# A change to a kernel

A Trainium2 kernel in raw Bass. Each change is traced through the code before it is run; then its result is given, and at the end why.

## The inputs

The reference program's inputs, by name, type and shape:

~~~text
x: float32 [4, 56, 56, 128]
L0_conv_ln1_w: float32 [128]
L0_conv_ln1_b: float32 [128]
L0_conv_w_qkv: float32 [128, 384]
L0_conv_b_qkv: float32 [384]
L0_conv_rpb: float32 [4, 49]
L0_conv_w_proj: float32 [128, 128]
L0_conv_b_proj: float32 [128]
L0_conv_ln2_w: float32 [128]
L0_conv_ln2_b: float32 [128]
L0_conv_w_fc1: float32 [128, 512]
L0_conv_b_fc1: float32 [512]
L0_conv_w_fc2: float32 [512, 128]
L0_conv_b_fc2: float32 [128]
L1_attn_Wq: float32 [128, 128]
L1_attn_bq: float32 [128]
L1_attn_Wk: float32 [128, 128]
L1_attn_bk: float32 [128]
L1_attn_Wv: float32 [128, 128]
L1_attn_bv: float32 [128]
L1_ffn_sigma: float32 [16]
L1_ffn_phi: float32 [4096, 16]
L1_ffn_M_u: float32 [4, 3, 128, 128]
L1_ffn_M_phi_plus: float32 [4, 16, 128, 128]
L1_ffn_M_phi_minus: float32 [4, 16, 128, 128]
L1_ffn_log_weights: float32 [4]
L1_ffn_gumbel: float32 [4]
~~~

## The kernel

This version passes the check below. Parts that the changes do not touch are left out, as marked.

~~~python
import concourse.bass as bass
from concourse import mybir
from concourse.alu_op_type import AluOpType as ALU
from contextlib import ExitStack
import numpy as np
F32 = mybir.dt.float32
BF16 = mybir.dt.bfloat16
I32 = mybir.dt.int32
ACT = mybir.ActivationFunctionType
NB, T, C, NH, HD = 4, 3136, 128, 4, 32
G = 98
NJ = 8
# ... lines 13 to 16 left out
FC, NCH, SLOTS = 28, 28, 784
TERMS = [(0, 0), (0, 1), (1, 0), (0, 2), (1, 1), (2, 0), (1, 2)]
KT = 16 * len(TERMS) + 6
NT = 49
LEAD = 9
# ... lines 22 to 29 left out
        self.buf, self.at = buf, 0
# ... lines 31 to 43 left out
def spread_steps(plan, at, *events):
    plan.setdefault(at, []).extend(events)
def order_ab():
    early, late = {}, {}
    for b in range(NB):
        for J in range(NJ):
# ... lines 50 to 58 left out
            if J == NJ - 1:
# ... lines 60 to 62 left out
                for i in range(NJ):
# ... lines 64 to 66 left out
                    if b == 0 and i % 4 == 3:
                        spread_steps(early, a1 + 4, ("x_again", i // 4))
    p = LEAD + NT * 3 + 1
    spread_steps(late, p, ("p_load", 0))
    spread_steps(late, p + 2, ("p_pick", 0))
    for c in range(5):
        spread_steps(late, p + 4 + 5 * c, ("p_mix", c))
        spread_steps(late, p + 7 + 5 * c, ("p_split", c))
    spread_steps(late, p + 30, ("p_root", 0))
# ... lines 76 to 81 stand in the diff
        n = u - LEAD
        if u == 3:
# ... lines 84 to 87 left out
        for lag, k in ((5, "out"), (4, "keep"), (3, "v_load")):
# ... lines 89 to 110 left out
def last_block(i):
    return min(NJ - 1, (8 * i + 10) // 7)
class Front:
    def __init__(self, nc, ctx, D, S, chains):
        self.D, self.S = D, S
        self.vc, self.gc = chains["dve"], chains["pool"]
        self.order = order_ab()
        self.banks = bank_table(self.order)
        sb = lambda name, shape, dt=F32: ctx.enter_context(nc.sbuf_tensor(name, shape, dt))
        self.psum = D["psum"]
        self.XR = sb("XR", [G, 3 * NJ, 512])
# ... lines 122 to 137 left out
        self.rs = z.part([NB * NJ, 4], G)
        self.nw = [z.part([4, 4], G) for _ in range(8)]
# ... lines 140 to 155 left out
        self.mp, self.mm, self.dif = (A[:, 1024 + 512 * i:1536 + 512 * i] for i in range(3))
        self.mo = [A[:, 2560 + 256 * i:2816 + 256 * i].bitcast(BF16) for i in range(2)]
        self.vp = [A[:, 784 * i:784 * i + 784].bitcast(BF16) for i in range(3)]
        self.vd = K0[0:G, 0:1792].rearrange("p (a x) -> p a x", a=8)
        self.ph = K0[0:G, 1792:2816].rearrange("p (a m k) -> p a m k", a=8, m=4)
# ... lines 161 to 166 stand in the diff
        return self.row(g).rearrange("j (m c) -> j m c", m=4)
    def bank(self, e, k, n, f=0):
# ... lines 169 to 176 left out
    def tensor(self, e):
        S = self.S
        po, pC = self.psum[6], self.psum[7]
        for k, n in self.order:
# ... lines 181 to 198 left out
            elif k == "scores":
                b, i, jx = n // NT, n // 7 % 7, n % 7
                if jx == 0:
                    e.wait_ge(S["spread"], n // 7 + 1)
                    e.wait_ge(S["k"], NJ * b + last_block(i) + 1)
                if n >= 2:
                    e.wait_ge(S["lmax"], n - 1)
# ... lines 206 to 219 left out
            elif k == "out":
# ... lines 221 to 225 left out
                vc, pt = self.VC[n % 4], self.PT[n % 3]
# ... lines 227 to 232 left out
            elif k == "m_proj":
                b, J = n // NJ, n % NJ
# ... lines 235 to 242 left out
            elif k == "m_turn":
                e.wait_ge(S["xnm"], n + 1)
                self.turn_rows(e, self.bank(e, k, n), self.XNm).then_inc(S["tm"], 1)
# ... lines 246 to 259 left out
            elif k == "m_cov":
                b, J = n // NJ, n % NJ
# ... lines 262 to 282 left out
            elif k == "a_apply":
                p = self.bank(e, k, n)
                e.wait_ge(S["xta"], n + 1)
                e.wait_ge(S["kvw"], 2 * (n // NJ) + 2)
                for m in range(4):
# ... lines 288 to 293 stand in the diff
                e.wait_ge(S["d_vd"], 16 * (n + 1))
                for a in range(8):
                    ins = e.matmul(p[:, 0:224], self.ph[:, a, :, :], self.vd[:, a, :], start=a == 0, stop=a == 7)
                ins.then_inc(S["vmul"], 1)
    def scalar(self, e):
        S, col = self.S, self.col
        for k, n in self.order:
# ... lines 301 to 318 left out
            elif k == "q_query":
                b, J = n // NJ, n % NJ
# ... lines 321 to 328 left out
            elif k == "q_key":
                b, J = n // NJ, n % NJ
                if J == 0 and b < 2:
                    e.wait_ge(S["kzero"], b + 1)
                if J == 0 and b >= 2:
                    e.wait_ge(S["scores"], NT * (b - 1))
# ... lines 335 to 375 left out
            elif k == "a_kv":
                e.wait_ge(S["cov"], NJ * n + NJ)
                if n:
                    e.wait_ge(S["addkv"], NJ * n)
                e.activation(self.kv[:, 0, :], self.psum[7][:, 0:128], ACT.Copy)
                e.activation(self.kv[:, 4, 0:1], self.psum[7][:, 128:129], ACT.Copy).then_inc(S["kvc"], 1)
            elif k == "a_turn":
# ... lines 383 to 386 left out
                e.activation(self.XTa[n % 2], p[:, 0:392], ACT.Copy).then_inc(S["xta"], 1)
            elif k == "p_pick":
                e.wait_ge(S["pz"], 1)
                e.activation(self.tm[:, 4:8], self.tm[:, 0:4], ACT.Exp, accum_out=self.tm[:, 17:18]).then_inc(S["pexp"], 1)
            elif k == "p_split":
                for par in range(2 if n < 4 else 1):
                    src, wide = (self.mp, self.dif)[par] if n < 4 else self.mm, 512 if n < 4 else 384
                    for i in range(3):
# ... lines 395 to 397 left out
                        else:
                            e.wait_ge(S["resid"], 2 * (2 * n + par) + i)
                        if t >= 2:
                            e.wait_ge(S[f"d_mo{t % 2}"], 16 * (t // 2))
                        e.activation(self.mo[t % 2][:, 0:wide], src[:, 0:wide], ACT.Copy).then_inc(S["cast"], 1)
            elif k == "p_root":
                for i in range(2):
                    if i == 0:
                        e.wait_ge(S["d_phi"], 16 * 12)
# ... lines 407 to 412 stand in the diff
                    e.wait_ge(S["root"], 2)
                else:
                    e.wait_ge(S["vcut"], n)
                p = self.psum[(0, 1, 5)[self.banks[k, n, 0][0]]]
                e.activation(self.vf, p[:, 0:224], ACT.Copy, scale=self.sg[:, 2:3]).then_inc(S["vf"], 1)
    def moments(self, v, k, g):
        ch, w = self.vc, self.nw[2 * k + g % 2]
        if g >= 2:
            v.wait_ge(self.S[f"rstd{k}"], g - 1)
        for m in range(4):
            ins = v.bn_stats(self.st[:, m, :], self.row(g)[:, 128 * m:128 * m + 128])
        ch.tick(ins)
# ... lines 425 to 433 left out
        v.tensor_scalar(self.rs[:, g, :].bitcast(I32), w[:, 1, :].bitcast(I32), -1, 0x5f3759df,
                        ALU.mult, ALU.add).then_inc(self.S[f"var{k}"], 1)
    def normed(self, v, g, x):
        for m in range(4):
            ins = v.tensor_scalar(x[:, m, 0:128], self.row(g)[:, 128 * m:128 * m + 128],
                                  self.mv[:, g, m, 0:1], self.rs[:, g, m:m + 1], ALU.subtract, ALU.mult)
        return ins
    def vector(self, v):
        S, ch = self.S, self.vc
        for k, n in self.order:
            if k == "setup" and n == 0:
                v.wait_ge(S["one0"], 1)
            elif k == "q_stats":
                if n < 24 and n % NJ == 0:
                    v.wait_ge(S[f"d_x{n // NJ}"], 16)
# ... lines 449 to 451 left out
            elif k == "q_value":
# ... lines 453 to 458 left out
                v.tensor_tensor(self.VS[n % 2].rearrange("j (m c) -> j m c", m=4), p[0:G, :].rearrange("j (m c) -> j m c", m=4),
                                self.rowb[0:G, 0:1, :].broadcast_to([G, 4, 128]), ALU.add).then_inc(S["v"], 1)
            elif k == "smax":
# ... lines 462 to 472 left out
                ins.then_inc(S["lmax"], 1)
# ... lines 474 to 519 left out
            elif k == "a_sum":
# ... lines 521 to 524 left out
                v.tensor_tensor(kv[:, 3, :], kv[:, 3, :], p[:, 0:128], ALU.add).then_inc(S["kvs"], 1)
# ... lines 526 to 532 left out
            elif k == "a_apply":
# ... lines 534 to 536 left out
                v.tensor_tensor(self.row(n), self.row(n), p[0:G, :], ALU.add).then_inc(S["t2"], 1)
                v.wait_ge(S["t2"], n + 1)
                self.moments(v, 3, n)
            elif k == "a_unorm":
# ... lines 541 to 543 left out
                self.normed(v, n, self.XNu[n % 2]).then_inc(S["xnu"], 1)
# ... lines 545 to 548 left out
            elif k == "p_split":
                for par in range(2 if n < 4 else 1):
                    src, wide = (self.mp, self.dif)[par] if n < 4 else self.mm, 512 if n < 4 else 384
                    for i in range(2):
                        t = 3 * (2 * n + par) + i
                        v.wait_ge(S["cast"], t + 1)
                        v.tensor_tensor(src[:, 0:wide], src[:, 0:wide], self.mo[t % 2][:, 0:wide], ALU.subtract).then_inc(S["resid"], 1)
            elif k == "p_root":
                sg = self.sg
                for i in range(2):
# ... lines 559 to 564 left out
                    ch.tick(v.tensor_tensor(sg[:, 3:4], sg[:, 3:4], s, ALU.mult))
                    v.wait_ge(ch.sem, ch.n)
# ... lines 567 to 572 stand in the diff
                    v.wait_ge(S["d_mo0"], 16 * 14)
                    v.wait_ge(S["d_mo1"], 16 * 13)
                v.wait_ge(S["vf"], n + 1)
                ch.tick(v.tensor_copy(self.vp[0][:, cs], self.vf))
                for i in (1, 2):
                    v.wait_ge(ch.sem, ch.n)
                    ch.tick(v.tensor_tensor(self.vf, self.vf, self.vp[i - 1][:, cs], ALU.subtract))
                    v.wait_ge(ch.sem, ch.n)
                    ins = v.tensor_copy(self.vp[i][:, cs], self.vf)
                    if i == 1:
                        ch.tick(ins)
                ins.then_inc(S["vcut"], 1)
    def pick(self, v):
        S, ch, w, lg, tm, mk = self.S, self.vc, self.D["wsel"], self.lg, self.tm, self.mk
        z, y, eq, h = tm[:, 0:4], tm[:, 4:8], tm[:, 8:12], tm[:, 12:16]
        v.wait_ge(S["d_pick"], 48)
        ch.tick(v.tensor_tensor(z, lg[:, 0:4], lg[:, 4:8], ALU.add))
        v.wait_ge(ch.sem, ch.n)
        ch.tick(v.reduce_max(tm[:, 16:17], z, mybir.AxisListType.X))
        v.wait_ge(ch.sem, ch.n)
        v.tensor_scalar(z, z, tm[:, 16:17], None, ALU.subtract).then_inc(S["pz"], 1)
        v.wait_ge(S["pexp"], 1)
        ch.tick(v.reciprocal(tm[:, 18:19], tm[:, 17:18]))
# ... lines 596 to 616 left out
    def mix(self, v, c):
        S, w = self.S, self.D["wsel"]
        for half, dst in enumerate((self.mp, self.mm) if c < 4 else (self.mm,)):
# ... lines 620 to 622 left out
            for i in range(4):
# ... lines 624 to 630 left out
                else:
                    ins = v.scalar_tensor_tensor(dst[:, 0:wide], self.ML[ld % 2][:, 0:wide], w[:, i:i + 1], dst[:, 0:wide],
                                                 ALU.mult, ALU.add)
                ins.then_inc(S["mixed"], 1)
        if c < 4:
            if c:
                v.wait_ge(S["cast"], 6 * c)
            v.wait_ge(S["mixed"], 10 * c + 8)
            v.tensor_tensor(self.dif, self.mp, self.mm, ALU.subtract).then_inc(S["mixed"], 1)
            v.wait_ge(S["mixed"], 10 * c + 9)
            v.tensor_tensor(self.mp, self.mp, self.mm, ALU.add).then_inc(S["mixed"], 1)
    def inverse_root(self, q, k, g):
        ch, w, y = self.gc, self.nw[2 * k + g % 2], self.rs[:, g, :]
        q.wait_ge(self.S[f"var{k}"], g + 1)
        for i in range(3):
            ch.tick(q.tensor_tensor(w[:, 2, :], y, y, ALU.mult))
            q.wait_ge(ch.sem, ch.n)
            ch.tick(q.tensor_tensor(w[:, 2, :], w[:, 2, :], w[:, 0, :], ALU.mult))
            q.wait_ge(ch.sem, ch.n)
            ch.tick(q.tensor_scalar(w[:, 2, :], w[:, 2, :], -0.5, 1.5, ALU.mult, ALU.add))
# ... lines 651 to 655 left out
        if k == 0:
            m_ = self.mv[:, g, :, 0]
            ch.tick(q.tensor_tensor(m_, m_, y, ALU.mult))
            q.wait_ge(ch.sem, ch.n)
            ins = q.tensor_scalar(m_, m_, -1.0, None, ALU.mult)
        ins.then_inc(self.S[f"rstd{k}"], 1)
    def gpsimd(self, q):
        S, ch = self.S, self.gc
        for k, n in self.order:
            if k == "setup" and n == 0:
                q.memset(self.biasN, BIG).then_inc(S["big"], 1)
                q.memset(self.XNc[:, :, 128:129], 1.0).then_inc(S["one0"], 1)
                q.memset(self.SB[0], 0.0).then_inc(S["zero"], 1)
# ... lines 669 to 685 left out
            elif k == "spread":
                b, i = n // 7, n % 7
                q.wait_ge(S["q"], NJ * b + (8 * i + 7) // 7 + 1 if i < 6 else NJ * b + NJ)
# ... lines 689 to 692 left out
                src = self.qT[b % 2].rearrange("c (r w) -> c r w", w=56)[:, 8 * i:8 * i + 8, :].rearrange(
# ... lines 694 to 703 left out
            elif k == "m_proj":
# ... lines 705 to 707 left out
                q.tensor_tensor(self.rows(n), self.rows(n), self.rowb[0:G, 1:2, :].broadcast_to([G, 4, 128]),
                                ALU.add).then_inc(S["addp"], 1)
                self.inverse_root(q, 1, n)
            elif k == "m_norm":
                q.wait_ge(S["xnm"], n + 1)
                q.tensor_tensor(self.rows(n), self.rows(n), self.rowb[0:G, 2:3, :].broadcast_to([G, 4, 128]),
                                ALU.add).then_inc(S["addf"], 1)
# ... lines 715 to 719 left out
            elif k == "a_norm":
                q.wait_ge(S["xna"], n + 1)
                q.wait_ge(S["kvw"], 2 * (n // NJ) + 2)
                q.tensor_tensor(self.rows(n), self.rows(n), self.kv[0:G, 4:5, :].broadcast_to([G, 4, 128]),
                                ALU.add).then_inc(S["addkv"], 1)
            elif k == "a_apply":
                self.inverse_root(q, 3, n)
            elif k == "p_load":
                q.wait_ge(S["scores"], 3 * NT)
                q.memset(self.sg, 1.0)
                q.memset(self.ph, 0.0).then_inc(S["pset"], 1)
# ... lines 731 to 736 stand in the diff
            "(J r) w c -> (J r w c)", r=7).rearrange("(J j x) -> j J x", J=NJ, j=G)[:, J0:J1, :])
    n_rest = 16 * (2 + 4 + 5 + 3 + 3)
    def setup(self, e, part):
        S, D, col = self.S, self.D, self.col
        zero = self.SB[0].rearrange("p a b -> p (a b)")
        biasD = D["biasD"]
        if part == 0:
            self.load_x(e, 0, 0, NJ).then_inc(S["d_x0"], 16)
# ... lines 745 to 751 left out
        elif part == 1:
            e.wait_ge(S["d_big"], 16)
            for h in range(NH):
                for qi in range(8):
                    dst = bass.AP(biasD.tensor, h * 12544 + qi * 1582, [[197, 8], [14, 7], [1, 7]])
                    src = bass.AP(D["rpb"].tensor, h * 49, [[0, 8], [7, 7], [1, 7]])
                    e.dma_start(dst, src).then_inc(S["d_rpb"], 16)
# ... lines 759 to 768 left out
        else:
            self.load_x(e, 1, 0, NJ).then_inc(S["d_x1"], 16)
# ... lines 771 to 781 left out
            self.load_x(e, 2, 0, NJ).then_inc(S["d_x2"], 16)
    def sync(self, e):
        S, D = self.S, self.D
        for k, n in self.order:
            if k == "setup":
                self.setup(e, n)
            elif k == "q_value":
                b, J = n // NJ, n % NJ
# ... lines 790 to 792 left out
            elif k == "v_load":
# ... lines 794 to 800 left out
                if n >= 4:
                    e.wait_ge(S["pv"], n - 3)
                for c in range(2):
                    e.dma_start(self.VC[n % 4][:, c, :], D["Vd"][b, 8 * i + 7 * c:8 * i + 7 * c + 7, 8 * jx:8 * jx + 14, :]
                                ).then_inc(S[f"d_vc{n % 4}"], 16)
# ... lines 806 to 812 stand in the diff
                e.dma_start(D["Un"][b, G * J:G * J + G, :].rearrange("j (m c) -> j m c", m=4),
                            self.XNu[n % 2][:, :, 0:128]).then_inc(S[f"d_un{n % 2}"], 16)
            elif k == "x_again":
                e.wait_ge(S["d_t2a" if n == 0 else "d_t2b"], 64)
                self.load_x(e, 3, 4 * n, 4 * n + 4).then_inc(S[f"d_x{3 + n}"], 16)
            elif k == "p_load":
                e.wait_ge(S["scores"], 3 * NT)
                e.dma_start(self.lg[:, 0:4], row_of(D["log_w"])).then_inc(S["d_pick"], 16)
                e.dma_start(self.lg[:, 4:8], row_of(D["gumbel"])).then_inc(S["d_pick"], 16)
                e.dma_start(self.mk, D["c_msk"].rearrange("(o i) j -> o i j", o=1).broadcast_to([128, 4, 8])).then_inc(S["d_pick"], 16)
                e.wait_ge(S["pset"], 1)
                for q in range(4):
                    e.dma_start(self.sg[32 * q:32 * q + 16, 0:1], col_of(D["sigma"])).then_inc(S["d_phi"], 16)
                phv = D["phi"][0:3136].rearrange("(a j m) k -> j a m k", j=G, m=4)
                for a in range(8):
                    e.dma_start(self.ph[:, a, :, 0:16], phv[:, a]).then_inc(S["d_phi"], 16)
            elif k == "p_mix":
                flat = lambda a: a.rearrange("k d e -> (k d e)").rearrange("(p x) -> p x", p=128)
                for half, M in enumerate((D["M_pp"], D["M_pm"]) if n < 4 else (D["M_u"],)):
                    for i in range(4):
# ... lines 833 to 838 left out
                        src = flat(M[i])[:, 512 * n:512 * n + 512] if n < 4 else flat(M[i])
                        e.dma_start(self.ML[ld % 2][:, 0:512 if n < 4 else 384], src).then_inc(S[f"d_ml{ld % 2}"], 16)
            elif k == "p_split":
                for par in range(2 if n < 4 else 1):
                    for i in range(3):
                        t = 3 * (2 * n + par) + i
                        e.wait_ge(S["cast"], t + 1)
                        if n < 4:
                            dst = D["Mbf"][par, i].rearrange("k x -> (k x)").rearrange("(p x) -> p x", p=128)[:, 512 * n:512 * n + 512]
# ... lines 848 to 853 stand in the diff
                e.dma_start(self.vd, D["c_vdft"][:, :, 224 * n:224 * n + 224]).then_inc(S["d_vd"], 16)
            elif k == "p_store":
                e.wait_ge(S["vcut"], 7)
                for i, (_, v) in enumerate(TERMS):
                    for q in range(4):
                        e.dma_start(D["VbD"][q % 2, 16 * i:16 * i + 16, :, 56 * (q // 2):56 * (q // 2) + 56],
                                    self.vp[v][32 * q:32 * q + 16, :].rearrange("k (c x) -> k c x", c=NCH)).then_inc(S["d_vb"], 16)
FRONT_SIGNALS = ("""
    big one0 zero kzero qbias bias spread scores lmax prob pn turn keep pv orow
    tq xnq xtq qmm q kmm k vmm v proj x1 addp xnm addf tm xtm fc1 hid fc2 x2 xnc cov
    kvc kv1 kvmm kvb kv2 kvsum kvs kvw xna ta xta app addkv t2 xnu
# ... lines 865 to 871 stand in the diff
        self.D, self.S, self.f = D, S, front
        XR, W = front.XR, front.W
        self.psum = D["psum"]
        self.F = XR[:, 8:24, :].rearrange("p a b -> p (a b)")[:, 0:6272].rearrange("p (c a x) -> p c a x", c=2, a=4)
        self.U = [v.rearrange("d (s m r) -> d s m r", m=4, r=2)
                  for v in (front.kP[1].rearrange("p a b -> p (a b)")[:, 0:3136], front.qT[1][:, :])]
        w = Carver(W)
        self.UA, self.UR, self.EV, self.OD = ([w.part([4, 256], G) for _ in range(2)] for _ in range(4))
        self.rev = D["rev"]
    def slot(self, i):
        return self.psum[(2, 3, 4, 6)[i % 4]]
    def wait_slot(self, e, i):
        if i >= 4:
            w, r = (i - 4) // 10, (i - 4) % 10
            if r < 2:
# ... lines 887 to 954 stand in the diff
        self.D, self.S, self.gc = D, S, chains["pool"]
        sb = lambda name, shape, dt=F32: ctx.enter_context(nc.sbuf_tensor(name, shape, dt))
        self.psum = D["psum"]
        self.M = D["zone"][:, :].bitcast(BF16)[0:KT].rearrange("p (a d e) -> p a e d", a=2, e=128)
        self.Gm = sb("Gm", [128, 2, 112, 128])
        self.V = [sb(f"V{i}", [KT, 2, 112], BF16) for i in range(2)]
        self.TW = [sb(f"TW{i}", [128, 3, FC]) for i in range(2)]
        self.UL = sb("UL", [128, NB, FC, 8])
# ... lines 963 to 967 left out
    def order():
        out = [("load", 0, 0)] + [("filter", 0, i) for i in range(32)]
        for s in range(2 * NCH):
            ch, par = s // 2, s % 2
# ... lines 972 to 989 left out
    def tensor(self, e):
        S = self.S
        e.wait_ge(S["zb"], 1)
        for k, s, i in self.order():
            ch, par = s // 2, s % 2
            if k == "filter":
                t = 32 * s + i
                if i == 0:
                    if s == 0:
                        e.wait_ge(S["d_m"], 16 * 18)
# ... lines 1000 to 1028 left out
    def evict_filter(self, e, s, i):
        src = self.psum[(32 * s + i) % 4].rearrange("d (e x) -> d x e", x=128)[:, 0:112, :]
# ... lines 1031 to 1036 left out
        ch = s // 2
# ... lines 1038 to 1043 left out
    def scalar(self, e):
        S = self.S
        for k, s, i in self.order():
            if k == "filter" and i % 2 == 0:
                dst, src = self.evict_filter(e, s, i)
                e.activation(dst, src, ACT.Copy).then_inc(S["gm_act"], 1)
            elif k == "sums" and s % 2 and i in (7, 13):
                dst, src = self.evict_sums(e, s, i // 4)
                e.activation(dst, src, ACT.Copy).then_inc(S["ys_act"], 1)
    def vector(self, v):
        S = self.S
        for k, s, i in self.order():
            if k == "filter" and i % 2:
                dst, src = self.evict_filter(v, s, i)
                v.tensor_copy(dst, src).then_inc(S["gm_dve"], 1)
            elif k == "sums" and s % 2 and i in (3, 11):
                dst, src = self.evict_sums(v, s, i // 4)
                v.tensor_copy(dst, src).then_inc(S["ys_dve"], 1)
    def gpsimd(self, q):
        S, ch = self.S, self.gc
        q.memset(self.zb[:, :], 0.0).then_inc(S["zb"], 1)
        for k, c, _ in self.order():
            if k != "load":
                continue
            u, u7, w, tmp = self.UL, self.U7[c % 2], self.TW[c % 2], self.tmp
# ... lines 1069 to 1093 left out
    def sync(self, e):
        S, D = self.S, self.D
        for k, c, _ in self.order():
            if k == "load":
                if c >= 2:
                    e.wait_ge(S["gmm"], 64 * (c - 1))
                    e.wait_ge(S["u7"], c - 1)
                e.dma_start(self.V[c % 2][:, :, :], D["VbD"][:, :, c, :].rearrange("a k x -> k a x")).then_inc(S[f"d_v{c % 2}"], 16)
                e.dma_start(self.TW[c % 2][:, :, :], D["c_tw"][:, FC * c:FC * c + FC].rearrange("(o a) s -> o a s", o=1
                            ).broadcast_to([128, 3, FC])).then_inc(S[f"d_tw{c % 2}"], 16)
                if c:
                    e.wait_ge(S["u7"], c)
                e.dma_start(self.UL.rearrange("d b s x -> d b (s x)"), D["Ud"][:, :, FC * 8 * c:FC * 8 * c + FC * 8]
                            ).then_inc(S["d_ul"], 16)
            elif k == "store":
                e.wait_ge(S["ys_act"], 2 * c + 2)
                e.wait_ge(S["ys_dve"], 2 * c + 2)
                for x in range(4):
                    e.dma_start(D["Yd"][FC * c:FC * c + FC].rearrange("(g s) r x -> s r g x", s=4)[x],
                                self.YS[32 * x:32 * x + 32, :, :]).then_inc(S["d_y"], 16)
            elif k == "ahead":
                e.wait_ge(S["gmm"], 64 * NCH)
                e.wait_ge(S["d_y"], 64 * (NCH - 1))
                for a in range(7):
                    load_y(e, D, D["YL0"], a, 0, 0).then_inc(S["d_yl0"], 16)
            elif k == "inverse":
                e.dma_start(D["IV"], D["c_inv"]).then_inc(S["d_iv"], 16)
        e.wait_ge(S["d_y"], 64 * NCH)
        load_y(e, D, D["YL0"], 7, 0, 0).then_inc(S["d_yl0"], 16)
FILTER_SIGNALS = "zb gmm gm_act gm_dve u7 sums ys_act ys_dve d_m d_v0 d_v1 d_tw0 d_tw1 d_ul d_y d_yl0 d_yl1 d_iv".split()
def load_y(e, D, yl, a, b, pp):
    src = D["Yd"][G * a:G * a + G].rearrange("s (p r b) x -> s b p r x", r=2, b=4)[:, b, 2 * pp:2 * pp + 2]
    return e.dma_start(yl[:, a], src)
class Inverse:
    def __init__(self, nc, ctx, D, S):
        self.D, self.S = D, S
# ... lines 1130 to 1137 left out
    def rows(self, A, n, k):
        b, pp = n // 2, n % 2
        return A[b, 392 * k:392 * k + 392, 256 * pp:256 * pp + 256].rearrange("(a p) x -> p a x", p=G)
# ... lines 1141 to 1150 left out
    def tensor(self, e):
        S, D = self.S, self.D
        e.wait_ge(S["d_iv"], 16)
        for t in range(33):
            n, jt = t // 4, t % 4
            if t < 32:
                i = self.bank("sum", t)
                self.wait_bank(e, i)
                p = self.psum[i % 8]
                for c in range(2):
                    for a in range(8):
                        if a in (0, 4) and c == 0 and jt == 0:
                            e.wait_ge(S["yc"], 2 * n + a // 4 + 1)
                        k = (a >= 4) ^ c
                        ins = e.matmul(p[0:G, 256 * c:256 * c + 256], D["IV"][:, c, a, G * jt:G * jt + G],
                                       self.YC[n % 2][:, int(k), a], start=a == 0, stop=a == 7)
                ins.then_inc(S["idft"], 1)
            if t:
                i = self.bank("turn", t - 1)
                self.wait_bank(e, i)
                e.wait_ge(S["tdif"], t)
                e.matmul(self.psum[i % 8][0:G, 0:256], D["rev"][:, :], self.TT[(t - 1) % 2][:, 1], start=True, stop=True
                         ).then_inc(S["tmm"], 1)
    def scalar(self, e):
        S = self.S
        for t in range(32):
            e.wait_ge(S["idft"], t + 1)
            if t >= 2:
                e.wait_ge(S["tsum"], t - 1)
            e.activation(self.S2[t % 2][:, :], self.psum[self.bank("sum", t) % 8][0:G, 256:512], ACT.Copy).then_inc(S["half"], 1)
    def combine(self, v, n, part):
        S, h, k = self.S, part // 2, part % 2
# ... lines 1183 to 1188 left out
        ins = v.tensor_tensor(yc[:, k, hs], yl[:, hs, :, 0, q:q + 128], yl[:, hs, :, 1, 128 - q:256 - q], op)
# ... lines 1190 to 1195 left out
    def vector(self, v):
        S, w = self.S, self.D["wsel"]
        for part in range(4):
            self.combine(v, 0, part)
        for t in range(33):
            n, jt = t // 4, t % 4
            if t < 32:
                p, tt = self.psum[self.bank("sum", t) % 8], self.TT[t % 2]
                v.wait_ge(S["half"], t + 1)
                if t >= 2:
                    v.wait_ge(S["tmm"], t - 1)
                v.tensor_tensor(tt[:, 1], p[0:G, 0:256], self.S2[t % 2][:, :], ALU.subtract).then_inc(S["tdif"], 1)
                v.tensor_tensor(tt[:, 0], p[0:G, 0:256], self.S2[t % 2][:, :], ALU.add).then_inc(S["tsum"], 1)
            if t:
                m, jm = (t - 1) // 4, (t - 1) % 4
                rn = self.RN[m % 2]
                v.wait_ge(S["tmm"], t)
                v.scalar_tensor_tensor(rn[:, 1, 3 - jm], self.psum[self.bank("turn", t - 1) % 8][0:G, 0:256],
                                       w[0:G, 15 - jm:16 - jm], rn[:, 1, 3 - jm], ALU.mult, ALU.add).then_inc(S["turned"], 1)
            if t < 32:
                rn = self.RN[n % 2]
                if jt == 0:
                    v.wait_ge(S[f"d_rn{n % 2}"], 32 * (n // 2 + 1))
                v.wait_ge(S["tsum"], t + 1)
                v.scalar_tensor_tensor(rn[:, 0, jt], tt[:, 0], w[0:G, 8 + jt:9 + jt], rn[:, 0, jt], ALU.mult, ALU.add).then_inc(S["kept"], 1)
                if n + 1 < 8:
                    self.combine(v, n + 1, jt)
    def sync(self, e):
        S, D = self.S, self.D
        for a in range(8):
            load_y(e, D, self.YL[1], a, 0, 1).then_inc(S["d_yl1"], 16)
        for k in range(2):
            e.dma_start(self.RN[0][:, k], self.rows(D["T2"], 0, k)).then_inc(S["d_rn0"], 16)
        for n in range(8):
            if n + 2 < 8:
                e.wait_ge(S["yc"], 2 * n + 2)
                for a in range(8):
                    load_y(e, D, self.YL[n % 2], a, (n + 2) // 2, n % 2).then_inc(S[f"d_yl{n % 2}"], 16)
            if n + 1 < 8:
                if n >= 1:
                    e.wait_ge(S[f"d_o{(n + 1) % 2}"], 32 * ((n - 1) // 2 + 1))
                for k in range(2):
                    e.dma_start(self.RN[(n + 1) % 2][:, k], self.rows(D["T2"], n + 1, k)).then_inc(S[f"d_rn{(n + 1) % 2}"], 16)
            e.wait_ge(S["turned"], 4 * n + 4)
            e.wait_ge(S["kept"], 4 * n + 4)
            for k in range(2):
                e.dma_start(self.rows(self.out, n, k), self.RN[n % 2][:, k]).then_inc(S[f"d_o{n % 2}"], 16)
# ... lines 1243 to 1260 stand in the diff
        banks = ctx.enter_context(nc.psum_tensor("banks", [128, 8 * 512], F32))
        zone = ctx.enter_context(nc.sbuf_tensor("zone", [128, 16384], F32))
        D = dict(x=x, ln1_w=ln1_w, ln1_b=ln1_b, w_qkv=w_qkv, b_qkv=b_qkv, rpb=rpb, w_proj=w_proj, b_proj=b_proj,
                 ln2_w=ln2_w, ln2_b=ln2_b, w_fc1=w_fc1, b_fc1=b_fc1, w_fc2=w_fc2, b_fc2=b_fc2,
                 Wq=Wq, bq=bq, Wk=Wk, bk=bk, Wv=Wv, bv=bv, sigma=sigma, phi=phi, M_u=M_u, M_pp=M_pp, M_pm=M_pm,
                 log_w=log_w, gumbel=gumbel, c_id=c_id, c_fwd=c_fwd, c_vdft=c_vdft, c_tw=c_tw, c_inv=c_inv,
                 c_ar=c_ar, c_msk=c_msk, c_rev=c_rev, out=out, zone=zone,
                 Vd=dr("Vd", [NB, PW, PW, C]), biasD=dr("biasD", [NH, 64, 196]), T2=dr("T2", [NB, SLOTS, 512]),
                 Un=dr("Un", [NB, SLOTS, 512]), Ud=dr("Ud", [128, NB, SLOTS * 8]), Yd=dr("Yd", [SLOTS, 32, 256]),
                 Mbf=dr("Mbf", [2, 3, 16, 16384], BF16), MUd=dr("MUd", [3, 3, 16384], BF16),
                 VbD=dr("VbD", [2, KT, NCH, 112], BF16), psum=[banks[:, 512 * i:512 * i + 512] for i in range(8)],
                 wsel=ctx.enter_context(nc.sbuf_tensor("wsel", [128, 24], F32)),
                 rev=ctx.enter_context(nc.sbuf_tensor("rev", [G, G], F32)),
                 IV=zone[0:G, 8192:14464].rearrange("p (c a x) -> p c a x", c=2, a=8),
                 YL0=zone[0:G, 0:8192].rearrange("p (a q r x) -> p a q r x", a=8, q=2, r=2))
# ... lines 1276 to 1316 stand in the diff
            filters.scalar(act)
            filters.vector(dve)
            filters.gpsimd(pool)
            filters.sync(sp)
            for e in (pe, act, dve, pool):
                e.drain().then_inc(S["filter_end"], 1)
            for e in (pe, act, dve, pool, sp):
                e.wait_ge(S["filter_end"], 4)
# ... lines 1325 to 1331 left out
def tables():
    NP_, J = 1568, 784
    even = np.arange(0, 784, 2)
    odd = np.arange(1, 784, 2)
    slots = np.concatenate([even, odd])
    j = np.arange(392)[:, None] + 0.5
    th = lambda a, f: 2 * np.pi * a * f / NP_
    fe, fo = even[None, :].astype(float), odd[None, :].astype(float)
    fi = fe.copy()
    fi[0, 0] = 784.0
    Fe = np.concatenate([np.cos(th(j, fe)), -np.sin(th(j, fo))], 1)
    Fo = np.concatenate([np.cos(th(j, fo)), -np.sin(th(j, fi))], 1)
    fwd = np.stack([Fe, Fo], 0).reshape(2, 4, 98, 784).transpose(2, 0, 1, 3)
    jj = np.arange(784)[:, None].astype(float)
    fs = slots[None, :].astype(float)
    V = np.empty((784, 784, 2))
    V[:, :, 0] = np.cos(th(jj, fs))
    V[:, :, 1] = -np.sin(th(jj, fs))
    V[:, 0, 1] = np.cos(th(jj[:, 0], 784.0))
    vdft = V.reshape(8, 98, 1568).transpose(1, 0, 2)
    tc, ts = np.cos(th(1.0, slots)), np.sin(th(1.0, slots))
    tci = tc.copy()
    tci[0] = -1.0
    tw = np.stack([tc, ts, tci])
    w = np.full(784, 2.0)
    w[0] = 1.0
    jr = np.arange(392)[None, :] + 0.5
    ev, od = slots[:392, None].astype(float), slots[392:, None].astype(float)
    wc = w[:392, None] / NP_
    evi = ev.copy()
    evi[0, 0] = 784.0
    C1 = np.concatenate([wc * np.cos(th(jr, ev)), -2.0 / NP_ * np.sin(th(jr, od))])
    C2 = np.concatenate([-wc * np.sin(th(jr, evi)), 2.0 / NP_ * np.cos(th(jr, od))])
    inv = np.stack([C1, C2], 0).reshape(2, 8, 98, 392).transpose(2, 0, 1, 3)
    f = lambda a: np.ascontiguousarray(a, dtype=np.float32)
    return f(fwd), f(vdft), f(tw), f(inv)
# ... lines 1368 to 1394 left out
~~~

## The check

Each version is built for the chip and then run in the instruction-level simulator with its race detector on. The run must end, and the outputs must be finite and agree with the reference within bounds. A version can fail by a data race, a semaphore race, a deadlock, NaN or inf, wrong values, a read of memory that it has not written, or a refusal by the build. The simulator fills memory that was never written with NaN and refuses most reads of bytes that still belong to an earlier tile.

## Change 1, to the kernel above

~~~diff
--- before.py
+++ after.py
@@ -76,6 +76,18 @@
     for c in range(7):
         spread_steps(late, p + 32 + 3 * c, ("p_vdft", c))
     spread_steps(late, p + 54, ("p_store", 0))
+    f = LEAD + NT * 4 + 13
+    spread_steps(late, f - 1, ("f_tables", 0), ("f_load", 0), ("f_load", 1))
+    jobs = [(w, i) for w in range(2 * NB) for i in range(10)]
+    for at, (w, i) in enumerate(jobs):
+        u = f + 5 + at // 5 if w < 6 else f + 20 + at // 5
+        if i == 0 and 0 < w < 7:
+            spread_steps(late, u if w < 5 else f + 20, ("f_load", w + 1))
+        if w == 6 and i == 0:
+            spread_steps(late, f + 20, ("w_load", 0))
+        spread_steps(late, u, ("f_turn", 2 * w + i) if i < 2 else ("f_dft", 8 * w + i - 2))
+        if w % 2 and i in (5, 9):
+            spread_steps(late, u, ("f_store", w - 1 + (i == 9)))
     last = max(max(early), max(late))
     order = [("setup", 0)]
     for u in range(last + 1):
@@ -161,6 +173,7 @@
         self.vf = K0[:, 2816:3040]
         self.lg, self.tm, self.sg = K0[:, 3040:3048], K0[:, 3080:3104], K0[:, 3104:3108]
         self.mk = K0[:, 3048:3080].rearrange("p (i j) -> p i j", i=4)
+        self.spec = Spectrum(D, S, self)
     def row(self, g):
         return self.XR[:, g % (3 * NJ), :]
     def rows(self, g):
@@ -288,6 +301,8 @@
                     ins = e.matmul(p[0:G, 128 * m:128 * m + 128], self.XTa[n % 2][:, G * m:G * m + G], self.kv[:, 2, :],
                                    start=True, stop=True)
                 ins.then_inc(S["app"], 1)
+            elif k in ("f_turn", "f_dft"):
+                self.spec.tensor(e, k, n)
             elif k == "p_vdft":
                 p = self.bank(e, k, n)
                 e.wait_ge(S["d_phi"], 16 * 12)
@@ -407,6 +422,8 @@
                     else:
                         e.wait_ge(S["root"], 1)
                     e.activation(self.sg[:, i + 1:i + 2], self.sg[:, i:i + 1], ACT.Sqrt).then_inc(S["sqrt"], 1)
+            elif k == "f_dft":
+                self.spec.scalar(e, k, n)
             elif k == "p_vdft":
                 e.wait_ge(S["vmul"], n + 1)
                 if n == 0:
@@ -567,6 +584,8 @@
                     ch.tick(v.tensor_tensor(r, r, sg[:, 3:4], ALU.add))
                     v.wait_ge(ch.sem, ch.n)
                     v.tensor_scalar(r, r, 0.5, None, ALU.mult).then_inc(S["root"], 1)
+            elif k == "f_turn":
+                self.spec.vector(v, k, n)
             elif k == "p_vdft":
                 cs = slice(224 * n, 224 * n + 224)
                 if n == 0:
@@ -731,6 +750,17 @@
             elif k == "p_store":
                 for par in range(2):
                     q.dma_start(self.D["VbD"][par, 112:118], self.D["c_ar"][par]).then_inc(S["d_ar"], 16)
+    def load_weights(self, e):
+        S, D = self.S, self.D
+        M = D["zone"][:, :].bitcast(BF16).rearrange("p (a x) -> p a x", a=2)
+        e.wait_ge(S["xnu"], NB * NJ)
+        e.wait_ge(S["d_mo0"], 16 * 14)
+        e.wait_ge(S["d_mo1"], 16 * 13)
+        for par in range(2):
+            for k, (m, _) in enumerate(TERMS):
+                e.dma_start(M[16 * k:16 * k + 16, par, :], D["Mbf"][par, m]).then_inc(S["d_m"], 16)
+            for r, tap in ((112, par), (115, 2)):
+                e.dma_start(M[r:r + 3, par, :], D["MUd"][:, tap, :]).then_inc(S["d_m"], 16)
     def load_x(self, e, b, J0, J1):
         s0 = NJ * (b % 3)
         return e.dma_start(self.XR[:, s0 + J0:s0 + J1, :], self.D["x"][b].rearrange(
@@ -806,7 +836,7 @@
             elif k == "a_apply":
                 b, J = n // NJ, n % NJ
                 e.wait_ge(S["t2"], n + 1)
-                e.dma_start(D["T2"][b, G * J:G * J + G, :], self.row(n)).then_inc(S["d_t2a" if n < 4 else "d_t2b" if n < 8 else "d_t2"], 16)
+                e.dma_start(D["T2"][b, G * J:G * J + G, :], self.row(n)).then_inc(S["d_t2a" if n < 4 else "d_t2b" if n < 8 else "d_t2" if n < 24 else "d_t2c"], 16)
             elif k == "a_unorm":
                 b, J = n // NJ, n % NJ
                 e.wait_ge(S["xnu"], n + 1)
@@ -848,6 +878,10 @@
                         else:
                             dst = D["MUd"][i].rearrange("k x -> (k x)").rearrange("(p x) -> p x", p=128)
                         e.dma_start(dst, self.mo[t % 2][:, 0:512 if n < 4 else 384]).then_inc(S[f"d_mo{t % 2}"], 16)
+            elif k in ("f_tables", "f_load", "f_store"):
+                self.spec.sync(e, k, n)
+            elif k == "w_load":
+                self.load_weights(e)
             elif k == "p_vdft":
                 if n:
                     e.wait_ge(S["vmul"], n)
@@ -865,7 +899,7 @@
     var0 var1 var2 var3 rstd0 rstd1 rstd2 rstd3
     pset pz pexp mixed cast resid sqrt root vmul vf vcut
     d_x0 d_x1 d_x2 d_x3 d_x4 d_first d_bv d_big d_rpb d_zero d_bias d_rest d_vs0 d_vs1 d_vc0 d_vc1 d_vc2 d_vc3
-    d_t2 d_t2a d_t2b d_un0 d_un1 d_pick d_phi d_ml0 d_ml1 d_mo0 d_mo1 d_vd d_vb d_ar
+    d_t2 d_t2a d_t2b d_t2c d_un0 d_un1 d_pick d_phi d_ml0 d_ml1 d_mo0 d_mo1 d_vd d_vb d_ar
 """).split()
 class Spectrum:
     def __init__(self, D, S, front):
@@ -887,68 +921,82 @@
                 e.wait_ge(self.S["evod"], 2 * w + r + 1)
             else:
                 e.wait_ge(self.S["fu"], 8 * w + r - 1)
-    def tensor(self, e, jobs):
+    def tensor(self, e, k, n):
         S = self.S
-        for w in jobs:
-            if w == 0:
+        if k == "f_turn":
+            w, a = n // 2, n % 2
+            if n == 0:
                 e.wait_ge(S["d_fwd"], 32)
-            e.wait_ge(S[f"d_u{w % 2}"], 32 * (w // 2 + 1))
-            for a in (0, 2):
-                i = 10 * w + a // 2
-                self.wait_slot(e, i)
-                p = self.slot(i)
-                for k in range(2):
-                    ins = e.matmul(p[0:G, 256 * k:256 * k + 256], self.rev[:, :], self.UR[w % 2][:, 3 - a - k, :], start=True, stop=True)
-                ins.then_inc(S["revmm"], 1)
-            e.wait_ge(S["evod"], 2 * w + 2)
-            for j in range(8):
-                blk, m, c = j // 4, j // 2 % 2, j % 2
-                half, src = c ^ blk, (self.EV, self.OD)[c][w % 2]
-                self.wait_slot(e, 10 * w + 2 + j)
-                p = self.slot(10 * w + 2 + j)
-                for a in range(4):
-                    ins = e.matmul(p[:, 0:392], src[:, a, 128 * m:128 * m + 128],
-                                   self.F[:, c, a, 392 * half:392 * half + 392], start=a == 0, stop=a == 3)
-                ins.then_inc(S["dft"], 1)
-    def scalar(self, e, jobs):
+                e.wait_ge(S["lmax"], NB * NT)
+                e.wait_ge(S["keep"], NB * NT)
+                e.wait_ge(S["orow"], 7 * NB)
+            if a == 0:
+                e.wait_ge(S[f"d_u{w % 2}"], 32 * (w // 2 + 1))
+            self.wait_slot(e, 10 * w + a)
+            p = self.slot(10 * w + a)
+            for x in range(2):
+                ins = e.matmul(p[0:G, 256 * x:256 * x + 256], self.rev[:, :], self.UR[w % 2][:, 3 - 2 * a - x, :], start=True, stop=True)
+            ins.then_inc(S["revmm"], 1)
+        elif k == "f_dft":
+            w, j = n // 8, n % 8
+            blk, m, c = j // 4, j // 2 % 2, j % 2
+            half, src = c ^ blk, (self.EV, self.OD)[c][w % 2]
+            if j == 0:
+                e.wait_ge(S["evod"], 2 * w + 2)
+            self.wait_slot(e, 10 * w + 2 + j)
+            p = self.slot(10 * w + 2 + j)
+            for a in range(4):
+                ins = e.matmul(p[:, 0:392], src[:, a, 128 * m:128 * m + 128], self.F[:, c, a, 392 * half:392 * half + 392],
+                               start=a == 0, stop=a == 3)
+            ins.then_inc(S["dft"], 1)
+    def scalar(self, e, k, n):
         S = self.S
-        for w in jobs:
-            mp = w % 2
-            for j in range(8):
-                blk, m, c = j // 4, j // 2 % 2, j % 2
-                if mp == 0 and j % 4 == 0 and w >= 2:
-                    e.wait_ge(S[f"d_ud{blk}"], 16 * (w // 2))
-                e.wait_ge(S["dft"], 8 * w + j + 1)
-                e.activation(self.U[blk][:, :, 2 * mp + m, c ^ blk], self.slot(10 * w + 2 + j)[:, 0:392], ACT.Copy).then_inc(S["fu"], 1)
-    def vector(self, v, jobs):
+        if k == "f_dft":
+            w, j = n // 8, n % 8
+            blk, m, c = j // 4, j // 2 % 2, j % 2
+            if w % 2 == 0 and j % 4 == 0 and w >= 2:
+                e.wait_ge(S[f"d_ud{blk}"], 16 * (w // 2))
+            e.wait_ge(S["dft"], n + 1)
+            e.activation(self.U[blk][:, :, 2 * (w % 2) + m, c ^ blk], self.slot(10 * w + 2 + j)[:, 0:392], ACT.Copy).then_inc(S["fu"], 1)
+    def vector(self, v, k, n):
         S = self.S
-        for w in jobs:
-            v.wait_ge(S[f"d_u{w % 2}"], 32 * (w // 2 + 1))
-            if w >= 2:
-                v.wait_ge(S["dft"], 8 * (w - 1))
-            for a in (0, 2):
-                v.wait_ge(S["revmm"], 2 * w + a // 2 + 1)
-                pv = self.slot(10 * w + a // 2)[0:G, :].rearrange("p (a x) -> p a x", a=2)
-                v.tensor_tensor(self.EV[w % 2][:, a:a + 2, :], self.UA[w % 2][:, a:a + 2, :], pv, ALU.add)
-                v.tensor_tensor(self.OD[w % 2][:, a:a + 2, :], self.UA[w % 2][:, a:a + 2, :], pv, ALU.subtract).then_inc(S["evod"], 1)
-    def tables(self, e):
+        if k == "f_turn":
+            w, a = n // 2, n % 2
+            if a == 0:
+                v.wait_ge(S[f"d_u{w % 2}"], 32 * (w // 2 + 1))
+                if w >= 2:
+                    v.wait_ge(S["dft"], 8 * (w - 1))
+            v.wait_ge(S["revmm"], n + 1)
+            pv = self.slot(10 * w + a)[0:G, :].rearrange("p (a x) -> p a x", a=2)
+            v.tensor_tensor(self.EV[w % 2][:, 2 * a:2 * a + 2, :], self.UA[w % 2][:, 2 * a:2 * a + 2, :], pv, ALU.add)
+            v.tensor_tensor(self.OD[w % 2][:, 2 * a:2 * a + 2, :], self.UA[w % 2][:, 2 * a:2 * a + 2, :], pv, ALU.subtract
+                            ).then_inc(S["evod"], 1)
+    def sync(self, e, k, n):
         S, D = self.S, self.D
-        e.wait_ge(S["d_t2"], 16 * 24)
-        e.dma_start(self.rev[:, :], D["c_rev"]).then_inc(S["d_fwd"], 16)
-        e.dma_start(self.F, D["c_fwd"]).then_inc(S["d_fwd"], 16)
-    def load(self, e, w):
-        b, mp = w // 2, w % 2
-        rows = lambda k: self.D["Un"][b, 392 * k:392 * k + 392, 256 * mp:256 * mp + 256].rearrange("(a p) x -> p a x", p=G)
-        if w >= 2:
-            e.wait_ge(self.S["evod"], 2 * (w - 2) + 2)
-        e.dma_start(self.UA[w % 2], rows(0)).then_inc(self.S[f"d_u{w % 2}"], 16)
-        e.dma_start(self.UR[w % 2], rows(1)).then_inc(self.S[f"d_u{w % 2}"], 16)
-    def store(self, e, w):
-        b = w // 2
-        for blk in range(2):
-            e.wait_ge(self.S["fu"], 8 * w + 4 * blk + 4)
-            e.dma_start(self.D["Ud"][:, b, 3136 * blk:3136 * blk + 3136], self.U[blk].rearrange("d s m r -> d (s m r)")
-                        ).then_inc(self.S[f"d_ud{blk}"], 16)
+        if k == "f_tables":
+            e.wait_ge(S["d_t2"], 16 * 16)
+            e.wait_ge(S["xnu"], 24)
+            e.dma_start(self.rev[:, :], D["c_rev"]).then_inc(S["d_fwd"], 16)
+            e.dma_start(self.F, D["c_fwd"]).then_inc(S["d_fwd"], 16)
+        elif k == "f_load":
+            b, mp = n // 2, n % 2
+            rows = lambda x: D["Un"][b, 392 * x:392 * x + 392, 256 * mp:256 * mp + 256].rearrange("(a p) x -> p a x", p=G)
+            if n == 0:
+                e.wait_ge(S["pv"], NB * NT)
+                e.wait_ge(S["d_un0"], 16 * 12)
+                e.wait_ge(S["d_un1"], 16 * 12)
+            if n == 6:
+                e.wait_ge(S["d_un0"], 16 * 16)
+                e.wait_ge(S["d_un1"], 16 * 16)
+            if n >= 2:
+                e.wait_ge(S["evod"], 2 * (n - 2) + 2)
+            e.dma_start(self.UA[n % 2], rows(0)).then_inc(S[f"d_u{n % 2}"], 16)
+            e.dma_start(self.UR[n % 2], rows(1)).then_inc(S[f"d_u{n % 2}"], 16)
+        elif k == "f_store":
+            b, blk = n // 2, n % 2
+            e.wait_ge(S["fu"], 16 * b + 8 + 4 * blk + 4)
+            e.dma_start(D["Ud"][:, b, 3136 * blk:3136 * blk + 3136], self.U[blk].rearrange("d s m r -> d (s m r)")
+                        ).then_inc(S[f"d_ud{blk}"], 16)
 SPECTRUM_SIGNALS = "d_fwd d_u0 d_u1 d_ud0 d_ud1 revmm evod dft fu".split()
 class Filters:
     def __init__(self, nc, ctx, D, S, chains):
@@ -1243,18 +1291,11 @@
         e.wait_ge(S["d_o0"], 32 * 4)
         e.wait_ge(S["d_o1"], 32 * 4)
 INVERSE_SIGNALS = "ycs yc idft half tdif tsum tmm turned kept d_rn0 d_rn1 d_o0 d_o1".split()
-def load_m(e, D, S):
-    M = D["zone"][:, :].bitcast(BF16).rearrange("p (a x) -> p a x", a=2)
-    for par in range(2):
-        for k, (m, _) in enumerate(TERMS):
-            e.dma_start(M[16 * k:16 * k + 16, par, :], D["Mbf"][par, m]).then_inc(S["d_m"], 16)
-        for r, tap in ((112, par), (115, 2)):
-            e.dma_start(M[r:r + 3, par, :], D["MUd"][:, tap, :]).then_inc(S["d_m"], 16)
 def program(nc, x, ln1_w, ln1_b, w_qkv, b_qkv, rpb, w_proj, b_proj, ln2_w, ln2_b, w_fc1, b_fc1, w_fc2, b_fc2,
             Wq, bq, Wk, bk, Wv, bv, sigma, phi, M_u, M_pp, M_pm, log_w, gumbel,
             c_id, c_fwd, c_vdft, c_tw, c_inv, c_ar, c_msk, c_rev, out):
     with ExitStack() as ctx:
-        names = FRONT_SIGNALS + SPECTRUM_SIGNALS + FILTER_SIGNALS + INVERSE_SIGNALS + ["front_end", "filter_end"]
+        names = FRONT_SIGNALS + SPECTRUM_SIGNALS + FILTER_SIGNALS + INVERSE_SIGNALS + ["filter_end"]
         S = {n: ctx.enter_context(nc.semaphore(n)) for n in names}
         chains = {n: Chain(ctx.enter_context(nc.semaphore(f"chain_{n}"))) for n in ("dve", "pool")}
         dr = lambda name, shape, dt=F32: nc.dram_tensor(name, shape, dt, kind="Internal").ap()
@@ -1276,41 +1317,16 @@
         pe, act, dve, pool, sp = nc.tensor, nc.scalar, nc.vector, nc.gpsimd, nc.sync
         with ExitStack() as c2:
             front = Front(nc, c2, D, S, chains)
-            spec = Spectrum(D, S, front)
             front.tensor(pe)
             front.scalar(act)
             front.vector(dve)
             front.gpsimd(pool)
             front.sync(sp)
             for e in (pe, act, dve, pool):
-                e.drain().then_inc(S["front_end"], 1)
-            for e in (pe, act, dve, pool, sp):
-                e.wait_ge(S["front_end"], 4)
-            spec.tensor(pe, range(8))
-            spec.scalar(act, range(8))
-            spec.vector(dve, range(8))
-            sp.wait_ge(S["d_un0"], 16 * 16)
-            sp.wait_ge(S["d_un1"], 16 * 16)
-            sp.wait_ge(S["d_t2a"], 64)
-            sp.wait_ge(S["d_t2b"], 64)
-            spec.tables(sp)
-            spec.load(sp, 0)
-            spec.load(sp, 1)
-            sp.wait_ge(S["d_mo0"], 16 * 14)
-            sp.wait_ge(S["d_mo1"], 16 * 13)
-            load_m(sp, D, S)
-            for w in range(8):
-                if w % 2:
-                    spec.store(sp, w)
-                if w + 2 < 8:
-                    spec.load(sp, w + 2)
-            sp.wait_ge(S["d_ud0"], 64)
-            sp.wait_ge(S["d_ud1"], 64)
-            sp.wait_ge(S["d_vb"], 16 * 28)
-            sp.wait_ge(S["d_ar"], 32)
-            for e in (pe, act, dve, pool):
                 e.wait_ge(S["d_ud0"], 64)
                 e.wait_ge(S["d_ud1"], 64)
+            for name, n in (("d_vb", 16 * 28), ("d_ar", 32), ("d_ud0", 64), ("d_ud1", 64)):
+                sp.wait_ge(S[name], n)
         with ExitStack() as c2:
             filters = Filters(nc, c2, D, S, chains)
             filters.tensor(pe)
~~~

### Trace

1. Hunks in order.
   - `order_ab` gains `f_tables`, `f_load`, `f_turn`, `f_dft`, `f_store` and `w_load` from f = 9 + 196 + 13 = 218.
   - `Front.__init__` builds `self.spec`, which views XR slots 8..23, W, `kP[1]` and `qT[1]`.
   - The PE, ACT and DVE loops dispatch f steps. PSUM banks are 2, 3, 4, 6.
   - `load_m` becomes `load_weights`, which writes `zone` and increments `d_m`.
   - The T2 store splits its semaphore: n 0..3 `d_t2a`, 4..7 `d_t2b`, 8..23 `d_t2`, 24..31 `d_t2c`.
   - SP dispatches f steps and `w_load`. The name list gains `d_t2c`.
   - Spectrum methods become one step per call. `front_end` goes.
   - The program tail keeps waits on `d_ud0`, `d_ud1`, `d_vb`, `d_ar`.

2. Job enumeration. at = 0 gives w=0, i=0, u = 223, `f_turn` 0. at = 1 gives `f_turn` 1, at = 2 gives `f_dft` 0. A middle one, at = 35: w=3, i=5, `f_dft` 27, and `f_store` 3-1+0 = 2. The last, at = 79: u = 238 + 15 = 253, `f_dft` 63, `f_store` 7. Store n has b = n//2 and blk = n%2. Its wait is `16 * b + 8 + 4 * blk + 4`: n=0 gives 12, reached by w=1, j=3, which is i=5, the same job that placed the store. n=7 gives 48+8+4+4 = 64, the last job. No store waits for a later step.

3. Loads. `f_load` 0 and 1 sit at 217. `f_load` 2 is placed at w=1, i=0 and waits `evod` >= 2, produced by turns 0 and 1 of w=0, which are earlier. `f_load` 6 and 7 and `w_load` go to 238. Load 7 waits `evod` >= 12, from w=5, at 233. Each half waits 32 per use, two DMAs of 16 each, so the full count is demanded. UR reuse is covered too, since `evod` follows `revmm`.

4. Could `f_load` 6 block SP on DMAs that SP issues later? It waits `d_un0` and `d_un1` >= 256, so all 32 `a_unorm` steps must stand before step 238. The placement of the last block's `a_unorm` is in lines left out; the offset `f + 20` looks chosen for it, but no printed line settles it.

5. F overlay. F takes 6272 floats from slot 8, so slots 8..20. Those slots belong to g 8..20. `f_tables` waits `d_t2` >= 256 and `xnu` >= 24. `d_t2` now has exactly 16 producers (n 8..23), 16*16 = 256, so a later store cannot fill the count. The last reader of those rows on DVE, `normed`, is counted in `xnu`. Rows 24..31 use slots 0..7, outside F. The load closes on those two waits.

6. PSUM. `f_turn` 0 waits `lmax` 196, `keep` 196 and `orow` 28 before bank 2 is written. Slot reuse: i = 4 gives w=0, r=4, waiting `fu` >= 3, when job 2, slot index 4-4 = 0... correction: i=4 computes (w, r) from i-4 = 0, so r = 0, and `evod` >= 1 is needed, which is the reader of slot 0. i = 12 gives r = 8, `fu` >= 7, the eviction of index 8 (j = 6). Both match. The front's projection banks come from `bank_table`, left out; `p_vdft` names only 0, 1, 5, disjoint from 2, 3, 4, 6.

7. U overlay. `kP[1]` and `qT[1]` serve b = 3. ACT writes U only after `dft`, which follows PE's wait on `lmax` 196, hence after every scores matmul, and the spreads those required. For b=1, store reuse: w=2, j=0 waits `d_ud0` >= 16, j=4 waits `d_ud1` >= 16. These are the stores of pair 0.

8. `load_weights` overwrites zone after `xnu` 32, `d_mo0` 224, `d_mo1` 208, and after `f_load` 6 on SP has waited both `d_un` at 256. The DMA readers of `XNu` are finished. `d_m` gets 18 DMAs, as the filter's `16 * 18` asks.

9. Removed block, waits one by one. `front_end` drain: engines now go on with `d_ud0`, `d_ud1` >= 64. The last `fu` follows the last `xnu` through `f_load` 6, so compute reads of the front are behind it. `d_mo`: moved. `d_un`: moved. `d_t2a` and `d_t2b`: still waited at 64 in `x_again`. `d_t2` at `16 * 24`: this was the wait for all stores n 8..31. The new one is `16 * 16` for n 8..23 only.

10. So who waits on `d_t2c`? The name appears in the `then_inc` and in FRONT_SIGNALS. The new tail loop reads `("d_vb", 16 * 28), ("d_ar", 32), ("d_ud0", 64), ("d_ud1", 64)`, without it. The Filters sync waits `gmm`, `u7`, `ys_*`, `d_y`. The Inverse sync waits `yc`, `d_o*`, `turned`, `kept`. The left-out lines are untouched by the change, and the name is new with it, so they cannot be expected to wait on it.

11. Is there an indirect order? The stores of rows 24..31 are issued on SP before later SP DMAs, and `f_load` 6 waits for the Un stores. That orders only the Un DMAs. The Trainium skill's DMA page ("Two DMAs through the same engine are not ordered") says a later DMA's completion does not show that an earlier one has written, and that only the completion semaphore gives the order. The strongly ordered semaphore write spans one SDMA engine, but a T2 row store has 98 partitions, whose spray need not match a later DMA's engines (98 divides by 14, others by 16). Whether a guarantee for all engines arises is left open here.

12. What collides. First, `D["T2"][3]` is read in Inverse at n = 6 and 7 by `self.rows(D["T2"], n + 1, k)` into RN, with b = n//2 = 3, after writes whose own semaphore nothing awaits: a possible RAW in DRAM. Second, the store's source, XR slots 0..7, is freed when the front's stack closes, and Filters allocates `Gm` of 2*112*128*4 = 114688 bytes per partition, plus V, TW, UL. ACT and DVE write there with only `d_ud`, `d_m`, `d_v0` behind them: a possible WAR in SBUF if that range overlaps. The DRAM pair needs no such overlap.

13. For contrast, `vp` read by the `d_vb` DMAs is safe: SP waits `d_vb` 448 before loading V, which the filter matmuls need before any Gm eviction.

14. Weighing. Job counts, slots, F and U overlays and zone all close; the placement of `a_unorm` against step 238 stays open as a possible hang. The missing wait on `d_t2c` is present on every schedule. Values would probably come out right in time, but the race detector should object to the unordered T2 store. The forecast is a data race.

Verdict before the run: it fails with a data race (chance of passing: 9 in 100).

### Result

The version failed with a semaphore race.

~~~text
SemaphoreRace: The program ends on core 0 but no engine of the core is ordered after these semaphore increments. Wait for each on core 0 before the program ends (a plain Pool drain also waits for Pool's own DMAs):
  semaphore $192 d_t2c: SP (I-19780) (incremented it to 16), SP (I-19782) (incremented it to 32), SP (I-19789) (incremented it to 48), 4 more, and last SP (I-19823) (incremented it to 128)
~~~

## Trying a fix

Step 10 found this: nothing waits on `d_t2c`. Its 8 `a_apply` stores, n 24..31, give the message's increments from 16 to 128. The tail needs SP to wait for 128 before it issues `Filters` loads and the later T2 reads; the other T2 names are already awaited.

~~~diff
--- before.py
+++ after.py
@@ -1326,5 +1326,5 @@
                 e.wait_ge(S["d_ud0"], 64)
                 e.wait_ge(S["d_ud1"], 64)
-            for name, n in (("d_vb", 16 * 28), ("d_ar", 32), ("d_ud0", 64), ("d_ud1", 64)):
+            for name, n in (("d_vb", 16 * 28), ("d_ar", 32), ("d_ud0", 64), ("d_ud1", 64), ("d_t2c", 16 * 8)):
                 sp.wait_ge(S[name], n)
         with ExitStack() as c2:
~~~

Eight stores of 16 make 128, all issued on SP before this wait, so it can be met. SP then orders the Inverse loads of T2 itself, and the V loads, on which the Gm evictions rest, follow it. A remaining risk is an overlap in left-out allocations, such as Pool's early `zb` memset. Gm is allocated first and is larger than rows 24..31, which makes the overlap unlikely. Chance of passing: 83 in 100.

The patched version passed the check.

The patched version passed: the run confirms that the wait for 128 can be met and that `d_t2c` was the unawaited name. It was not run on a chip. The patch cures the fault and gives up only the overlap of these stores with the `Filters` loads. A wait in `Inverse.sync` before the T2 load of job 6 would allow more, but not order the reuse of XR. That the Gm evictions rest on the V loads is only likely, since the PE's wait for them stands in left-out lines.

## Why change 1 failed

The deciding rule comes from the message: before the program ends, some engine of the core must be ordered after each DMA's semaphore increment. Before the change one name covered rows 8 to 31, and `tables` waited `e.wait_ge(S["d_t2"], 16 * 24)` for them all.

On a chip, the DMA page's rule applies too: a DMA that reads what an earlier one wrote waits on its completion semaphore. The filter phase lies between, so stale data looks unlikely.

The trace in hindsight. Steps 9 and 10 found the cause. The classification went wrong in steps 12 and 14. They took the T2 read as what the checker would name, and never asked what it requires of a DMA's increment that nobody waits for. The printed tail already suggested that question: `d_vb`, `d_ar` and both `d_ud` are awaited by name, and Inverse ends with waits on `d_o0` and `d_o1`.

The failing run reported no data race. The message comes at the program's end and names no T2 pair. Step 12's overlap of `Gm` with XR remained conditional. Its loop index is off by one: `self.rows(D["T2"], n + 1, k)` reads jobs 6 and 7 at n = 5 and 6. Step 11 was too quick to say that the awaited Un stores order only themselves: the DMA page says that a strongly ordered increment lands after every earlier write from its SDMA engine, across queues, and the later Un stores have the same 98 partitions as the T2 stores, so they may use the same engines.

Step 4's possible hang at `f_load` 6 is absent: the message for the failing version itself says that the program ends. The patched version also has the T2 pair ordered, by the new SP wait. The job counts, slot waits and F overlay in steps 2, 5 and 6 recount correctly.

To carry over. When a change splits a DMA semaphore by index range, look up the waiter of every new name and add up its full count. A DMA's increment that no engine of the core is ordered after before the program ends, for instance by a wait or, for Pool's own DMAs, by a plain Pool drain, is reported by this checker as a semaphore race, whether or not a data hazard follows from it.
